# A change to a kernel

A Trainium2 kernel in raw Bass. Each change is traced through the code before it is run; then its result is given, and at the end why.

## The kernel

This version passes the check below. Parts that the changes do not touch are left out, as marked.

~~~python
from contextlib import ExitStack
from itertools import count
import concourse.bass as bass
from concourse import mybir
ALU = mybir.AluOpType
ACT = mybir.ActivationFunctionType
AX_X = mybir.AxisListType.X
F32 = mybir.dt.float32
BF16 = mybir.dt.bfloat16
I32 = mybir.dt.int32
U32 = mybir.dt.uint32
ds = bass.ds
P = 128
B = 2
T = 1024
D = 1024
NT = B * T // P
TT = T // P
# ... lines 19 to 38 left out
KEEP = 128
AIM = KEEP - 3.5
MASKED = -1e18
TAKEN = -3e38
SEG = TT * (TT + 1) // 2 * P
NS = 2 * (TT - 1)
PASSES = 5
# ... lines 46 to 48 left out
WIDE = 2.0 ** 116
ALL_KEPT = -1e17
FP8 = mybir.dt.float8e4
def off(i):
    return P * i * (i + 1) // 2
def chunks(n, size=BANK):
    return [(a, min(size, n - a)) for a in range(0, n, size)]
def over_tiles(eng, step, peeled=1):
# ... lines 57 to 62 left out
def inv_sqrt(nc, dve, x, x_half, tmp, y, steps=3):
    nc.vector.tensor_scalar(y.bitcast(I32), x.bitcast(I32), -0.5, float(0x5F3759DF), ALU.mult, ALU.add)
    dve.drain()
    for _ in range(steps):
# ... lines 67 to 72 left out
def layer_norm(nc, dve, x, stats, mv, rstd, out, gather=True):
# ... lines 74 to 79 left out
    v, v_half, tmp, y = (rstd[:, k:k + 1] for k in range(4))
# ... lines 81 to 85 left out
def token_map(nc, ids, embedding, compat, const, h_dram):
    with ExitStack() as ctx:
        sb = lambda n, s, d=F32: ctx.enter_context(nc.sbuf_tensor(n, s, d))
        ps = lambda n, s: ctx.enter_context(nc.psum_tensor(n, s, F32))
        sem = lambda n: ctx.enter_context(nc.semaphore(n))
# ... lines 91 to 103 left out
        shifted, exped, prob_ready = sem("t_shifted"), sem("t_exped"), sem("t_prob_ready")
        pT_done, pT_ready, pc_done, pc_ready = sem("t_pT_done"), sem("t_pT_ready"), sem("t_pc_done"), sem("t_pc_ready")
        map_done, h_ready, stored = sem("t_map_done"), sem("t_h_ready"), [sem(f"t_stored{k}") for k in range(4)]
        with nc.Block() as block:
            @block.gpsimd
            def _(pool):
# ... lines 110 to 117 left out
            def _(sp):
# ... lines 119 to 126 left out
            def _(dve):
# ... lines 128 to 130 left out
                nc.vector.tensor_tensor(prob[:, :, :], rows[:, :, :], top[:, :].unsqueeze(2).to_broadcast([P, NT, C]),
                                        ALU.subtract).then_inc(shifted, 1)
# ... lines 133 to 137 left out
                nc.vector.tensor_tensor(prob[:, :, :], rows[:, :, :], top[:, :].unsqueeze(2).to_broadcast([P, NT, C]),
                                        ALU.mult).then_inc(prob_ready, 1)
# ... lines 140 to 148 left out
            def _(pe):
                pe.wait_ge(const_in, 32)
                pe.wait_ge(prob_ready, 1)
# ... lines 152 to 169 left out
            def _(act):
# ... lines 171 to 179 left out
def wait_alone(eng, sem, value, met, met_value):
    if isinstance(value, int):
        eng.wait_ge(sem, value)
# ... lines 183 to 187 left out
def project(nc, tag, w_in, use, w_dram, const, h_dram, qk_dram, v_dram):
    with ExitStack() as ctx:
        sb = lambda n, s, d=F32: ctx.enter_context(nc.sbuf_tensor(tag + n, s, d))
        ps = lambda n, s: ctx.enter_context(nc.psum_tensor(tag + n, s, F32))
        sem = lambda n: ctx.enter_context(nc.semaphore(tag + n))
# ... lines 193 to 204 left out
        stats, mv, rstd = sb("stats", [P, 2, 12]), sb("mv", [P, 2, 2]), sb("rstd", [P, 2, 4])
# ... lines 206 to 219 left out
        with nc.Block() as block:
            @block.sync
            def _(sp):
# ... lines 223 to 242 left out
                def step(j, par):
# ... lines 244 to 259 left out
            def _(pe):
# ... lines 261 to 291 left out
                def step(j, par, first, last):
# ... lines 293 to 305 left out
            def _(act):
# ... lines 307 to 317 left out
                def step(j, par, first, last):
# ... lines 319 to 337 left out
            def _(pool):
                def step(j, par, first, last):
# ... lines 340 to 350 left out
                    nc.gpsimd.tensor_tensor(lo, x, mid, ALU.subtract).then_inc(parts_ready, 1)
# ... lines 352 to 359 left out
            def _(dve):
# ... lines 361 to 369 left out
                def rotate(j, par, n):
# ... lines 371 to 386 left out
                    nc.vector.tensor_tensor(rot[:, par, a:e], rot[:, par, a:e], half[:, n, 0:e - a],
                                            ALU.add).then_inc(rope_done, 1)
                def step(j, par, first, last):
# ... lines 390 to 406 left out
def load_queries_keys(sp, gi, q, k, qk_dram, arrived, wait=None):
# ... lines 408 to 417 left out
def load_values(sp, gi, v, v_dram, arrived, wait=None):
# ... lines 419 to 422 left out
    sp.dma_start(v, v_dram[:, ds(v_at, TT * DH)]).then_inc(arrived, 16)
# ... lines 424 to 435 left out
def wait_met(eng, sem, value):
    if not (isinstance(value, int) and value <= 0):
        eng.wait_ge(sem, value)
def attention(nc, const, qk_dram, v_dram, o_dram):
# ... lines 440 to 446 left out
    WIDE = TT + 1
# ... lines 448 to 461 left out
    with ExitStack() as ctx:
        sb = lambda n, s, d=F32: ctx.enter_context(nc.sbuf_tensor("a0_" + n, s, d))
        ps = lambda n, s: ctx.enter_context(nc.psum_tensor("a0_" + n, s, F32))
        sem = lambda n: ctx.enter_context(nc.semaphore("a0_" + n))
# ... lines 466 to 491 left out
        with nc.Block() as block:
            @block.sync
            def _(sp):
# ... lines 495 to 513 left out
            def _(pe):
                pe.wait_ge(const_ready, 1)
                def body(at, first, last):
# ... lines 517 to 565 left out
                    for s in range(STEPS):
                        turn(s)
                        if s + 2 < STEPS or not last:
# ... lines 569 to 571 left out
                    if last:
# ... lines 573 to 575 left out
            def _(pool):
                def body(at, first, last):
                    for u in range(UNITS):
                        wait_alone(pool, inv_ready, at(UNITS, u + 1), const_in, 32)
                        nc.gpsimd.tensor_copy(inv_wide[:, u % 2, :].rearrange("p (s c) -> p s c", c=DH),
                                              inv[:, u % 2, :].unsqueeze(2).to_broadcast([P, SPU, DH])).then_inc(wide_ready, 1)
                over_pairs(pool, body)
            @block.scalar
            def _(act):
                def body(at, first, last):
                    def exps(s):
# ... lines 587 to 590 left out
                        elif not first:
# ... lines 592 to 594 left out
                        nc.scalar.activation(prob[:, s % 2, 0:w], ps_s[:, s % 2, 0:w], ACT.Exp,
                                             bias=shift[:, s % 4:s % 4 + 1],
                                             accum_out=total[:, u % 2, j:j + 1]).then_inc(exp_done, 1)
# ... lines 598 to 611 left out
                    for s in range(STEPS):
                        if s + 1 < STEPS or not last:
# ... lines 614 to 617 left out
                    if last:
# ... lines 619 to 621 left out
            def _(dve):
# ... lines 623 to 625 left out
                def body(at, first, last):
# ... lines 627 to 644 left out
                    def normalise(u):
                        x = u % UNITS // UPG
                        high, low = PAIRED[u % UPG]
                        dve.wait_ge(invT_ready, at(UNITS, u + 1))
                        nc.vector.tensor_tensor(
                            o[:, x, :].rearrange("p (i c) -> p i c", c=P)[:, low:high + 1:high - low, :],
                            ps_o[:, u % 2, 0:2 * P].rearrange("p (i c) -> p i c", c=P),
                            invT[:, u % 2, :].rearrange("p (i c) -> p i c", c=P), ALU.mult).then_inc(o_ready, 1)
                    if first:
                        maxima(0)
                    for s in range(STEPS):
                        if s + 1 < STEPS or not last:
# ... lines 657 to 660 left out
                        if s % SPU == 3 and not (first and s < SPU):
                            normalise(s // SPU - 1)
                    if last:
                        invert(UNITS - 1)
                        normalise(UNITS - 1)
                over_pairs(dve, body)
def kept_attention(nc, const, qk_dram, v_dram, o_dram):
    PAIRS = B * H // 2
    PPG = G // 2
    TILES = [(m, i) for m in range(2) for i in range(TT)]
    RANKED = [(m, i) for m, i in TILES if i]
# ... lines 672 to 677 stand in the diff
        sem = lambda n: ctx.enter_context(nc.semaphore("a1_" + n))
        ident, bias_f = sb("ident", [P, P]), sb("bias_f", [P, P])
        ident_b, bias_b = sb("ident_b", [P, P], BF16), sb("bias_b", [P, P], BF16)
        table = sb("table", [P, 3, NS])
        iota, bits = sb("iota", [P, 8]), sb("bits", [P, NS])
        q, k, v = sb("q", [P, 2, G, T], BF16), sb("k", [P, 2, T], BF16), sb("v", [P, TT * DH])
        x = sb("x", [P, 2, 2 * SEG])
# ... lines 685 to 697 stand in the diff
        ends = sb("ends", [P, 2, NS])
        span, new, open_ = sb("span", [P, 2, NS]), sb("new", [P, NS]), sb("open", [P, NS], I32)
        over, equal, gap = sb("over", [P, NS]), sb("equal", [P, NS]), sb("gap", [P, NS])
        rank, nine = sb("rank", [P, NS]), sb("nine", [P, NS, 9])
        hot, pick = sb("hot", [P, NS, 8]), sb("pick", [P, NS, 8])
        limit, follow = sb("limit", [P, NS]), sb("follow", [P, NS])
        fail, marked = sb("fail", [P, NS]), sb("marked", [P, NS])
# ... lines 705 to 711 left out
        t_ready, signs_done = sem("t_ready"), sem("signs_done")
        exp_done, prob_ready = sem("exp_done"), sem("prob_ready")
# ... lines 714 to 716 left out
        def ps_seg(m, i):
            return m * SEG + off(i)
        def stages(s):
            return dict(score=s + 1 < PAIRS, search=0 <= s < PAIRS, keep=0 <= s - 1 < PAIRS, value=0 <= s - 2 < PAIRS)
        ALL = dict(score=True, search=True, keep=True, value=True)
# ... lines 722 to 730 left out
        def share(seq, part, parts):
            return seq[len(seq) * part // parts:len(seq) * (part + 1) // parts]
        with nc.Block() as block:
            @block.sync
            def _(sp):
                sp.dma_start(ident[:, :], const["ident"]).then_inc(const_in, 16)
                sp.dma_start(bias_f[:, :], const["causal"]).then_inc(const_in, 16)
                sp.dma_start(table[:, :, :], const["search"].rearrange("p (a n) -> p a n", a=3)).then_inc(const_in, 16)
# ... lines 739 to 742 left out
                def load_next(g):
                    load_queries_keys(sp, g + 1, q[:, :, :, :], k[:, :, :], qk_dram, qk_in,
                                      lambda: wait_alone(sp, s_done, g * (4 * TT) + 4 * TT, const_in, 80))
# ... lines 746 to 760 left out
            def _(pe):
                pe.wait_ge(const_ready, 1)
                def slot(s, par, st):
                    def scores(n):
# ... lines 765 to 767 left out
                        if not (isinstance(s, int) and s < 0 and n < 2):
                            pe.wait_ge(x_ready, (s + 1) * (2 * TT) + (n - 1))
# ... lines 770 to 777 left out
                    def turn(n, m, i, a, w):
                        if n >= 2:
                            pe.wait_ge(probT_ready, (s - 2) * TURNED + (n - 1))
                        for c in range(0, w, P):
                            at = ps_seg(m, i) + a + c
# ... lines 783 to 791 left out
                    def values(n):
                        m, i = TILES[n]
                        strip, c = (2 * m + i // 4) * DH, i % 4 * P
                        last = [c for c in CH if c[1:3] == (m, i)][-1][0]
                        pe.wait_ge(probT_ready, (s - 2) * TURNED + (last + 2))
# ... lines 797 to 801 left out
                    if st["value"]:
                        if par == 0:
                            pe.wait_ge(v_in, (s - 2) * 8 + 16)
                        pe.wait_ge(prob_ready, (s - 2) * NS + NS)
# ... lines 806 to 808 left out
                        for n in range(2 * TT):
# ... lines 810 to 814 left out
                        values(2 * TT - 1)
                    if st["score"]:
                        for n in range(2 * TT):
# ... lines 818 to 820 left out
            def _(act):
                def slot(s, par, st):
                    def evac(n, m, i, a, w):
                        tile = TILES.index((m, i))
                        act.wait_ge(turn_done, (s - 2) * TURNED + (n + 2))
                        nc.scalar.copy(probT[:, tile % 2, a:a + w], ps_t[:, (n + 1) % 3, 0:w]).then_inc(probT_ready, 1)
                    def inverse_evac():
# ... lines 828 to 834 stand in the diff
                    def evacs(step):
                        if st["value"]:
                            for k, c in enumerate(CH):
                                if min(after[k], EVAC_PASSES * NS - 1) == step:
                                    if k == 0:
                                        inverse_evac()
                                    evac(*c)
                    def count(p):
                        if p == 0:
                            act.drain()
# ... lines 845 to 853 stand in the diff
                                evacs(p * NS + n)
                        ins.then_inc(signs_done, 1)
                        evacs(p * NS + NS - 1)
                    def exps(n, y):
                        m, i = TILES[n]
                        at, w = ps_seg(m, i), (i + 1) * P
                        if i:
                            ins = nc.scalar.activation(prob[:, y, at:at + w], x[:, y, at:at + w], ACT.Exp,
                                                       bias=shift[:, y, n:n + 1])
                        else:
                            ins = nc.scalar.activation(prob[:, y, at:at + w], x[:, y, at:at + w], ACT.Exp,
                                                       bias=shift[:, y, n:n + 1], accum_out=total[:, y, n:n + 1])
                        ins.then_inc(exp_done, 1)
                    EXPS = {2: range(0, 6), 3: range(6, 11), 4: range(11, 2 * TT)}
                    for p in range(PASSES):
                        if st["search"]:
                            count(p)
                        else:
                            for n in range(NS):
                                evacs(p * NS + n)
                        if st["search"] and p in EXPS:
                            if p == 2 and st["value"]:
                                act.wait_ge(turn_done, (s - 2) * TURNED + TURNED)
                            for n in EXPS[p]:
                                exps(n, par)
                over_slots(act, slot)
            @block.vector
            def _(dve):
                dve.wait_ge(const_in, 80)
                nc.vector.tensor_copy(ident_b[:, :], ident[:, :])
                nc.vector.tensor_copy(bias_b[:, :], bias_f[:, :]).then_inc(const_ready, 1)
# ... lines 885 to 890 stand in the diff
                dve.drain()
                for z in range(2):
                    for c in (2, 4):
                        nc.vector.tensor_copy(state[:, z, c, :], aim)
# ... lines 895 to 914 stand in the diff
                        dve.drain()
# ... lines 916 to 922 stand in the diff
                            nc.vector.scalar_tensor_tensor(out=bracket[:, z, end, 0, :], in0=dev[:, :],
                                                           scalar=way * 2 * REACH, in1=t0, op0=ALU.mult, op1=ALU.add)
                    def narrow(p):
                        low = bracket[:, par, 0, :, :]
                        dve.wait_ge(signs_done, s * PASSES + (p + 1))
                        nc.vector.tensor_tensor(miss, state[:, par, 3, :], aim, ALU.subtract)
                        nc.vector.tensor_tensor(side[:, :, :], state[:, par, 3:5, :], state[:, par, 2:4, :], ALU.is_lt)
                        if p == PASSES - 2:
                            nc.vector.tensor_scalar(bracket[:, par, :, 1, :], bracket[:, par, :, 1, :], FADE, None, ALU.mult)
                        dve.drain()
                        nc.vector.copy_predicated(bracket[:, par, :, :, :], side[:, :, :].unsqueeze(2).to_broadcast([P, 2, 2, NS]),
                                                  state[:, par, 0:2, :].unsqueeze(1).to_broadcast([P, 2, 2, NS]))
                        nc.vector.tensor_tensor(gap[:, :], miss, miss, ALU.mult)
                        if p == 0:
                            nc.vector.tensor_tensor(new[:, :], miss, dev[:, :], ALU.mult)
                            dve.drain()
                            nc.vector.tensor_scalar(open_[:, :], gap[:, :], CLOSE ** 2, None, ALU.is_gt)
                            nc.vector.tensor_tensor(new[:, :], new[:, :], t, ALU.add)
                        else:
                            dve.drain()
                            nc.vector.tensor_tensor(span[:, :, :], low, bracket[:, par, 1, :, :], ALU.subtract)
                            nc.vector.tensor_scalar(open_[:, :], gap[:, :], CLOSE ** 2, None, ALU.is_gt)
                            dve.drain()
                            nc.vector.reciprocal(rs[:, :], span[:, 1, :])
                            nc.vector.tensor_tensor(new[:, :], span[:, 0, :], low[:, 1, :], ALU.mult)
                            dve.drain()
                            nc.vector.tensor_tensor(new[:, :], new[:, :], rs[:, :], ALU.mult)
                            dve.drain()
                            nc.vector.tensor_tensor(new[:, :], low[:, 0, :], new[:, :], ALU.subtract)
                        dve.drain()
                        nc.vector.copy_predicated(t, open_[:, :], new[:, :]).then_inc(t_ready, 1)
                    def rank_steps(n, r):
                        m, i = RANKED[n]
# ... lines 956 to 962 stand in the diff
                    def rank_some(mine):
                        todo = [rank_steps(n, k % 2) for k, n in enumerate(mine)]
                        for c in range(len(mine) + 1 if todo else 0):
                            for d in (1, 0):
                                if 0 <= c - d < len(mine):
                                    todo[c - d][d]()
# ... lines 969 to 974 stand in the diff
                        nc.vector.tensor_scalar(rank[:, :], off_aim, 0.5, KEEP - AIM, ALU.mult, ALU.add)
                        nc.vector.scalar_tensor_tensor(out=equal[:, :], in0=over[:, :], scalar=2.0 / WIDE,
                                                       in1=off_aim, op0=ALU.mult, op1=ALU.subtract)
                        dve.drain()
                        nc.vector.tensor_tensor(hot[:, :, :], iota[:, :].unsqueeze(1).to_broadcast([P, NS, 8]),
                                                rank[:, :].unsqueeze(2).to_broadcast([P, NS, 8]), ALU.is_equal)
                        dve.drain()
                        nc.vector.tensor_tensor(pick[:, :, :], hot[:, :, :], nine[:, :, 0:8], ALU.mult)
                        dve.drain()
                        nc.vector.tensor_reduce(limit[:, :], pick[:, :, :], AX_X, ALU.add)
                        nc.vector.tensor_tensor(hot[:, :, :], hot[:, :, :], nine[:, :, 1:9], ALU.mult)
                        dve.drain()
                        nc.vector.tensor_reduce(follow[:, :], hot[:, :, :], AX_X, ALU.add)
# ... lines 988 to 990 left out
                        nc.vector.scalar_tensor_tensor(out=fail[:, :], in0=equal[:, :], scalar=0.5 - 2 * AIM,
                                                       in1=fail[:, :], op0=ALU.is_ge, op1=ALU.max)
                        dve.drain()
                        nc.vector.scalar_tensor_tensor(out=marked[:, :], in0=fail[:, :], scalar=1.0, in1=bits[:, :],
                                                       op0=ALU.mult, op1=ALU.mult, accum_out=code[:, 0:1])
                        nc.vector.copy_predicated(limit[:, :], fail[:, :].bitcast(I32), everything[:, :].to_broadcast([P, NS]))
# ... lines 997 to 1004 left out
                    def select_exactly(n):
                        m, i = RANKED[n]
                        at, w = ps_seg(m, i), (i + 1) * P
# ... lines 1008 to 1019 left out
                        nc.vector.copy_predicated(x[:, y, at:at + w], lost, floor[:, :].to_broadcast([P, w]))
                        dve.drain()
                    def keep(r):
                        m, i = RANKED[r]
                        n = TILES.index((m, i))
                        at, w = ps_seg(m, i), (i + 1) * P
                        return nc.vector.scalar_tensor_tensor(out=prob[:, y, at:at + w], in0=x[:, y, at:at + w],
                                                              scalar=limit[:, r:r + 1], in1=prob[:, y, at:at + w],
                                                              op0=ALU.is_ge, op1=ALU.mult,
                                                              accum_out=total[:, y, n:n + 1])
                    def fetch(n):
                        m, i = TILES[n]
                        at, w = ps_seg(m, i), (i + 1) * P
                        dve.wait_ge(s_done, (s + 1) * (2 * TT) + (n + 1))
                        nc.vector.tensor_scalar(x[:, y, at:at + w], ps_s[:, n % 2, 0:w], 1.0, None, ALU.mult, ALU.max,
                                                accum_out=top[:, y, n:n + 1]).then_inc(x_ready, 1)
                    def normalise():
                        dve.wait_ge(pv_done, (s - 2) * (2 * TT) + 2 * TT)
                        dve.wait_ge(probT_ready, (s - 2) * TURNED + 1)
                        if not (isinstance(s, int) and s == 2):
                            dve.wait_ge(o_out, (s - 2) * 32)
                        nc.vector.tensor_tensor(o[:, :], ps_o[:, :], invT[:, :], ALU.mult).then_inc(o_ready, 1)
                    def invert():
# ... lines 1043 to 1045 left out
                        nc.vector.tensor_copy(inv_wide[:, :].rearrange("p (j q c) -> p j q c", j=4, q=4),
                                              inv[:, :].rearrange("p (q j) -> p j q", j=4).unsqueeze(3).to_broadcast(
                                                  [P, 4, 4, DH])).then_inc(inv_ready, 1)
                    def exact_where_needed():
                        dve.reg_load(which, failing[:, :])
                        with dve.If_ne(which, 0):
# ... lines 1052 to 1055 left out
                            for n in range(NS):
                                dve.reg_alu(this, which, 1 << n, ALU.bitwise_and)
                                with dve.If_ne(this, 0):
                                    select_exactly(n)
                                    if n in KEEPS[2]:
                                        keep(n)
                                dve.nop()
                        dve.nop()
                        dve.drain()
# ... lines 1065 to 1071 stand in the diff
                            rank_some(RANKS[p])
# ... lines 1073 to 1091 stand in the diff
                        if st["search"] and p < PASSES - 1:
                            narrow(p)
                            dve.drain()
                which, this = dve.alloc_register("which"), dve.alloc_register("this")
                over_slots(dve, slot)
def mixture(nc, tag, w_in, use, wo_dram, ar_dram, b_dram, base_dram, bias_dram, const, h_dram, o_dram, out_dram, turned):
    top2 = base_dram is not None
    AR = ER + NE
    with ExitStack() as ctx:
        sb = lambda n, s, d=F32: ctx.enter_context(nc.sbuf_tensor(tag + n, s, d))
        ps = lambda n, s: ctx.enter_context(nc.psum_tensor(tag + n, s, F32))
        sem = lambda n: ctx.enter_context(nc.semaphore(tag + n))
# ... lines 1104 to 1115 left out
        stats, mv, rstd = sb("stats", [P, 12]), sb("mv", [P, 2]), sb("rstd", [P, 4])
# ... lines 1117 to 1119 left out
        expd, best, at, at_f = sb("expd", [P, NE]), sb("best", [P, 8]), sb("at", [P, 8], U32), sb("at_f", [P, 2])
# ... lines 1121 to 1131 left out
        with nc.Block() as block:
            @block.sync
            def _(sp):
# ... lines 1135 to 1156 left out
                def step(j, par):
# ... lines 1158 to 1165 left out
                with sp.Fori(0, NT // 2 - 1) as r:
                    for c in (0, 1):
                        step(r * 2 + c, c)
# ... lines 1169 to 1173 left out
            def _(pe):
# ... lines 1175 to 1229 left out
                def step(j, par, first, last):
                    if not first:
                        low_transpose(j - 1)
                    if not last and not turned:
# ... lines 1234 to 1236 left out
                    if not last:
# ... lines 1238 to 1243 left out
                    if not last:
# ... lines 1245 to 1251 left out
                over_tiles(pe, step, 3)
# ... lines 1253 to 1255 left out
            def _(act):
                def evac(j, done, to, ready):
                    act.wait_ge(done, j + 1)
                    for a, n in chunks(D):
                        m = nc.scalar.copy(to[:, a:a + n], ps_t[:, a:a + n])
# ... lines 1261 to 1272 left out
                def step(j, par, first, last):
# ... lines 1274 to 1278 left out
                    nc.scalar.activation(expd[:, :], logit[:, :], ACT.Exp, bias=neg[:, :],
                                         accum_out=total[:, :]).then_inc(exp_done, 1)
# ... lines 1281 to 1288 left out
            def _(dve):
# ... lines 1290 to 1302 left out
                def route(j, par):
# ... lines 1304 to 1311 left out
                    nc.vector.tensor_scalar(neg[:, :], top[:, :], -1.0, None, ALU.mult).then_inc(neg_ready, 1)
# ... lines 1313 to 1339 left out
                    nc.vector.tensor_tensor(low[:, :].rearrange("p (e r) -> p e r", r=R),
                                            ps_a[:, 0:ER].rearrange("p (e r) -> p e r", r=R),
                                            mix[:, :].unsqueeze(2).to_broadcast([P, NE, R]),
                                            ALU.mult).then_inc(low_ready, 1)
                def finish(j, par):
# ... lines 1345 to 1350 left out
                    nc.vector.tensor_tensor(y[:, par, :], ps_y[:, :], h[:, par, :], ALU.add).then_inc(y_ready, 1)
                def step(j, par, first, last):
# ... lines 1353 to 1361 left out
def last_mixture(nc, tag, w_in, use, wo_dram, ar_dram, b_dram, bias_dram, const, h_dram, o_dram, out_dram, turned):
    AR = ER + NE
    RING = 4
    with ExitStack() as ctx:
        sb = lambda n, s, d=F32: ctx.enter_context(nc.sbuf_tensor(tag + n, s, d))
        ps = lambda n, s: ctx.enter_context(nc.psum_tensor(tag + n, s, F32))
        sem = lambda n: ctx.enter_context(nc.semaphore(tag + n))
# ... lines 1369 to 1374 left out
        stats, mv, rstd = sb("stats", [P, 12]), sb("mv", [P, 2]), sb("rstd", [P, 4])
# ... lines 1376 to 1387 left out
        with nc.Block() as block:
            @block.sync
            def _(sp):
# ... lines 1391 to 1418 left out
            def _(pe):
                def out_transposes(j):
# ... lines 1421 to 1423 left out
                    elif j:
# ... lines 1425 to 1429 left out
                def out_project(j):
# ... lines 1431 to 1435 left out
                    for c, (a, n) in enumerate(chunks(D)):
# ... lines 1437 to 1493 left out
            def _(act):
                def evac(j, done, to, ready):
                    act.wait_ge(done, j + 1)
                    for a, n in chunks(D):
                        m = nc.scalar.copy(to[:, a:a + n], ps_t[:, a:a + n])
# ... lines 1499 to 1512 left out
                def weigh(j):
                    act.wait_ge(neg_ready, j + 1)
                    nc.scalar.activation(expd[:, :], logit[:, :], ACT.Exp, bias=neg[:, :],
                                         accum_out=total[:, :]).then_inc(exp_done, 1)
# ... lines 1517 to 1528 left out
            def _(dve):
                def residual(j):
                    dve.wait_ge(h_in[j % RING], landed(j))
                    x = h[:, j % RING, :]
                    for n, (a, w) in enumerate(chunks(D)):
                        dve.wait_ge(wo_done, j * 2 + (n + 1))
                        nc.vector.tensor_tensor(x[:, a:a + w], ps_wo[:, a:a + w], x[:, a:a + w],
                                                ALU.add).then_inc(added, 1)
                        dve.drain()
                        nc.vector.bn_stats(stats[:, 6 * n:6 * n + 6], x[:, a:a + w])
                    if j:
                        dve.wait_ge(hT_done, j)
                    layer_norm(nc, dve, x, stats[:, :], mv[:, :], rstd[:, :], hn[:, :], False).then_inc(hn_ready, 1)
                def route(j):
                    dve.wait_ge(a_done, j + 1)
                    nc.vector.tensor_tensor(logit[:, :], ps_a[:, ER:AR], bias[:, 0:NE], ALU.add)
# ... lines 1545 to 1549 left out
                    nc.vector.tensor_scalar(mix[:, :], expd[:, :], inv[:, :], LORA * NE, ALU.mult, ALU.mult)
# ... lines 1551 to 1553 left out
                    nc.vector.tensor_tensor(low[:, :].rearrange("p (e r) -> p e r", r=R),
                                            ps_a[:, 0:ER].rearrange("p (e r) -> p e r", r=R),
                                            mix[:, :].unsqueeze(2).to_broadcast([P, NE, R]),
                                            ALU.mult).then_inc(low_ready, 1)
                def finish(j):
# ... lines 1559 to 1561 left out
                    nc.vector.tensor_tensor(y[:, j % 2, :], ps_y[:, :], h[:, j % RING, :], ALU.add).then_inc(y_ready, 1)
# ... lines 1563 to 1571 left out
def constants():
    import numpy as np
    from math import erf, sqrt
    inv_freq = (np.float32(1.0) / np.float32(10000.0) ** (np.arange(HALF, dtype=np.float32) / np.float32(HALF)))
    ang = np.arange(T, dtype=np.float32)[:, None] * inv_freq[None, :].astype(np.float32)
    cos, sin = np.cos(ang), np.sin(ang)
    rope = np.concatenate([cos, cos, -sin, sin], axis=1).astype(np.float32)
    rope = rope.reshape(TT, P, 2 * DH).transpose(1, 0, 2).reshape(P, TT * 2 * DH)
    rope = np.concatenate([rope * np.float32(SCALE), rope], axis=1)
    causal = np.where(np.arange(P)[None, :] > np.arange(P)[:, None], MASKED, 0.0).astype(np.float32)
    row = np.arange(P)[:, None]
    tile = np.tile(np.arange(1, TT), 2)[None, :]
    keys = tile * P + row + 1
    share = np.clip(1 - AIM / keys, 0.02, 0.98)
    low, high = np.full(share.shape, -4.0), np.full(share.shape, 4.0)
    for _ in range(40):
        z = (low + high) / 2
        under = np.vectorize(lambda a: (1 + erf(a / sqrt(2))) / 2)(z) < share
# ... lines 1590 to 1596 stand in the diff
    return {"ident": np.eye(P, dtype=np.float32), "rope": np.ascontiguousarray(rope), "causal": causal,
            "search": np.ascontiguousarray(search), "bits": np.ascontiguousarray(bits), "iota": np.ascontiguousarray(iota)}
def build(nc, t, out, const):
    dram = lambda n, s, d=F32: nc.dram_tensor(n, s, d, kind="Internal").ap()
    h0, h1 = dram("h0", (B * T, D)), dram("h1", (B * T, D))
    qk0, v0, o0 = dram("qk0", (SPLITS * QK, B * T), BF16), dram("v0", (P, HKV * NT * DH)), dram("o0", (D, B * T))
    qk1, v1, o1 = dram("qk1", (SPLITS * QK, B * T), BF16), dram("v1", (P, HKV * NT * DH)), dram("o1", (D, B * T))
# ... lines 1604 to 1612 left out
def kernel(**inputs):
    import numpy as np
    import concourse.bacc as bacc
    from concourse.bass_utils import run_bass_kernel_spmd as run
    x = {k: np.asarray(v) for k, v in inputs.items()}
    arrays = {
# ... lines 1619 to 1621 left out
        "wqkv0": np.concatenate([x["L0_attn_Wq"], x["L0_attn_Wk"], x["L0_attn_Wv"]], axis=1),
        "wo0": x["L0_attn_Wo"],
        "ar0": np.concatenate([x["L0_ffn_A"].reshape(ER, D), x["L0_ffn_W_router"]], axis=0).T,
# ... lines 1625 to 1627 left out
        "wqkv1": np.concatenate([x["L1_attn_Wq"], x["L1_attn_Wk"], x["L1_attn_Wv"]], axis=0).T,
        "wo1": x["L1_attn_Wo"].T,
        "ar1": np.concatenate([x["L1_ffn_A"].reshape(ER, D), x["L1_ffn_Wr"]], axis=0).T,
# ... lines 1631 to 1636 left out
    for group, aps in ((arrays, taps), (consts, tabs)):
        for name, a in group.items():
            a = np.ascontiguousarray(a)
# ... lines 1640 to 1645 left out
~~~

## The check

Each version is built for the chip and then run in the instruction-level simulator with its race detector on. The run must end, and the outputs must be finite and agree with the reference within bounds. A version can fail by a data race, a semaphore race, a deadlock, NaN or inf, wrong values, a read of memory that it has not written, or a refusal by the build. The simulator fills memory that was never written with NaN and refuses most reads of bytes that still belong to an earlier tile.

## Change 1, to the kernel above

~~~diff
--- before.py
+++ after.py
@@ -672,6 +672,8 @@
     CH = [(n, m, i, a, w) for n, (m, i, a, w) in enumerate(
         (m, i, a, w) for m, i in TILES for a, w in chunks((i + 1) * P))]
     NC = len(CH)
+    SHORT = [n for n, (m, i) in enumerate(RANKED) if i == 1]
+    SHORT_W = 2 * P
     with ExitStack() as ctx:
         sb = lambda n, s, d=F32: ctx.enter_context(nc.sbuf_tensor("a1_" + n, s, d))
         ps = lambda n, s: ctx.enter_context(nc.psum_tensor("a1_" + n, s, F32))
@@ -685,13 +687,13 @@
         prob = sb("prob", [P, 2, 2 * SEG])
         probT = sb("probT", [P, 2, T])
         o = sb("o", [P, BANK])
-        sign, last = sb("sign", [P, SEG], FP8), sb("last", [P, 2 * SEG], FP8)
+        sign, last = sb("sign", [P, SEG + P], FP8), sb("last", [P, 2 * SEG], FP8)
         below = sb("below", [P, 2, T])
         top, shift = sb("top", [P, 2, 2 * TT]), sb("shift", [P, 2, 2 * TT])
         total, inv = sb("total", [P, 2, 2 * TT]), sb("inv", [P, 2 * TT])
         inv_wide, invT = sb("inv_wide", [P, BANK]), sb("invT", [P, BANK])
-        stats, mv = sb("stats", [P, NS, 6]), sb("mv", [P, NS, 2])
-        var, var_h, tmp, rs, dev = (sb(n, [P, NS]) for n in ("var", "var_h", "tmp", "rs", "dev"))
+        stats, two = sb("stats", [P, NS, 6]), sb("two", [P, 1])
+        var, var_h, tmp, rs, dev, mean2 = (sb(n, [P, NS]) for n in ("var", "var_h", "tmp", "rs", "dev", "mean2"))
         state = sb("state", [P, 2, 5, NS])
         bracket = sb("bracket", [P, 2, 2, 2, NS])
         side = sb("side", [P, 2, NS], I32)
@@ -828,7 +830,7 @@
                         act.wait_ge(turn_done, (s - 2) * TURNED + 1)
                         nc.scalar.copy(invT[:, :], ps_t[:, 0, :]).then_inc(probT_ready, 1)
                     EVAC_PASSES, BETWEEN = 2, 40
-                    counted = [sum(2 + i for _, i in (RANKED * EVAC_PASSES)[:k]) + BETWEEN * (k // NS)
+                    counted = [sum(2 + i for _, i in (RANKED * EVAC_PASSES)[:k] if i > 1) + BETWEEN * (k // NS)
                                for k in range(EVAC_PASSES * NS + 1)]
                     moved = [sum(c[4] for c in CH[:k]) for k in range(NC)]
                     after = [sum(f * moved[-1] < g * counted[-1] for f in counted[1:]) for g in moved]
@@ -845,9 +847,11 @@
                         wait_alone(act, t_ready, s * PASSES + (p + 1), const_in, 80)
                         for n, (m, i) in enumerate(RANKED):
                             at, w = ps_seg(m, i), (i + 1) * P
-                            if n == TT - 1:
-                                act.drain()
-                            to = last[:, at:at + w] if p == PASSES - 1 else sign[:, off(i):off(i) + w]
+                            if n in SHORT:
+                                if n:
+                                    act.drain()
+                                continue
+                            to = last[:, at:at + w] if p == PASSES - 1 else sign[:, off(i) + P:off(i) + P + w]
                             ins = nc.scalar.activation(to, x[:, par, at:at + w], ACT.Sign, scale=-1.0, saturate=False,
                                                        bias=state[:, par, 0, n:n + 1], accum_out=state[:, par, 3, n:n + 1])
                             if n < NS - 1:
@@ -885,6 +889,7 @@
                 nc.vector.memset(code[:, :], 0.0)
                 nc.vector.memset(floor[:, :], MASKED)
                 nc.vector.memset(everything[:, :], ALL_KEPT)
+                nc.vector.memset(two[:, :], 2.0)
                 quantile, per_sign, aim = (table[:, k_, :] for k_ in range(3))
                 nc.vector.memset(ends[:, 0, :], -2 * BEND * REACH)
                 nc.vector.memset(ends[:, 1, :], 2 * BEND * REACH)
@@ -895,20 +900,34 @@
                 def slot(s, par, st):
                     y = 1 - par
                     t, miss = state[:, par, 0, :], state[:, par, 1, :]
+                    def count_short(p):
+                        dve.drain()
+                        for n in SHORT:
+                            m, i = RANKED[n]
+                            at = ps_seg(m, i)
+                            xs, tn = x[:, par, at:at + SHORT_W], state[:, par, 0, n:n + 1]
+                            if p < PASSES - 1:
+                                nc.vector.scalar_tensor_tensor(out=sign[:, m * SHORT_W:(m + 1) * SHORT_W], in0=xs, scalar=tn,
+                                                               in1=two[:, :].to_broadcast([P, SHORT_W]), op0=ALU.is_lt,
+                                                               op1=ALU.mult, saturate=False,
+                                                               accum_out=state[:, par, 3, n:n + 1])
+                            else:
+                                nc.vector.tensor_scalar(last[:, at:at + SHORT_W], xs, tn, 0.5, ALU.is_lt, ALU.subtract,
+                                                        saturate=False)
+                    def gather(n, z):
+                        m, i = RANKED[n]
+                        at = ps_seg(m, i)
+                        step = 1 if i == 1 else 2 if i < 4 else 4
+                        nc.vector.bn_stats(stats[:, n, :], x[:, z, at:at + i * P:step])
                     def start(z):
                         t0 = state[:, z, 0, :]
                         dve.drain()
-                        for n, (m, i) in enumerate(RANKED):
-                            at = ps_seg(m, i)
-                            step = 1 if i == 1 else 2 if i < 4 else 4
-                            nc.vector.bn_stats(stats[:, n, :], x[:, z, at:at + i * P:step])
+                        nc.vector.scalar_tensor_tensor(out=var[:, :], in0=stats[:, :, 2], scalar=1e-20, in1=stats[:, :, 5],
+                                                       op0=ALU.add, op1=ALU.add)
+                        nc.vector.tensor_tensor(mean2[:, :], stats[:, :, 1], stats[:, :, 4], ALU.add)
                         nc.vector.tensor_scalar(shift[:, z, :], top[:, z, :], -1.0, None, ALU.mult)
                         dve.drain()
-                        for n in range(NS):
-                            nc.vector.bn_aggr(mv[:, n, :], stats[:, n, :])
-                        dve.drain()
-                        nc.vector.tensor_scalar(var[:, :], mv[:, :, 1], 1e-20, None, ALU.add)
-                        nc.vector.tensor_scalar(var_h[:, :], mv[:, :, 1], 1e-20, -0.5, ALU.add, ALU.mult)
+                        nc.vector.tensor_scalar(var_h[:, :], var[:, :], -0.5, None, ALU.mult)
                         dve.drain()
                         inv_sqrt(nc, dve, var[:, :], var_h[:, :], tmp[:, :], rs[:, :], 1)
                         nc.vector.tensor_tensor(dev[:, :], var[:, :], rs[:, :], ALU.mult)
@@ -916,7 +935,8 @@
                         nc.vector.tensor_tensor(tmp[:, :], dev[:, :], quantile, ALU.mult)
                         nc.vector.tensor_copy(bracket[:, z, :, 1, :], ends[:, :, :])
                         dve.drain()
-                        nc.vector.tensor_tensor(t0, tmp[:, :], mv[:, :, 0], ALU.add).then_inc(t_ready, 1)
+                        nc.vector.scalar_tensor_tensor(out=t0, in0=mean2[:, :], scalar=0.5, in1=tmp[:, :], op0=ALU.mult,
+                                                       op1=ALU.add).then_inc(t_ready, 1)
                         nc.vector.tensor_tensor(dev[:, :], dev[:, :], per_sign, ALU.mult)
                         dve.drain()
                         for end, way in ((0, 1), (1, -1)):
@@ -956,7 +976,7 @@
                         at, w = ps_seg(m, i), (i + 1) * P
                         return (
                             lambda: nc.vector.scalar_tensor_tensor(out=below[:, r, 0:w], in0=last[:, at:at + w],
-                                                                   scalar=WIDE, in1=x[:, y, at:at + w], op0=ALU.mult,
+                                                                   scalar=2 * WIDE if n in SHORT else WIDE, in1=x[:, y, at:at + w], op0=ALU.mult,
                                                                    op1=ALU.min, accum_out=over[:, n:n + 1]),
                             lambda: nc.vector.max(nine[:, n, 1:9], below[:, r, 0:w]),
                         )
@@ -969,6 +989,10 @@
                             dve.drain()
                     def choose():
                         off_aim = state[:, y, 1, :]
+                        nc.vector.tensor_scalar(state[:, y, 3, SHORT[0]:SHORT[1] + 1:SHORT[1] - SHORT[0]],
+                                                over[:, SHORT[0]:SHORT[1] + 1:SHORT[1] - SHORT[0]], 2 / WIDE, 2.0 * SHORT_W,
+                                                ALU.mult, ALU.add)
+                        dve.drain()
                         nc.vector.tensor_tensor(off_aim, state[:, y, 3, :], aim, ALU.subtract)
                         nc.vector.tensor_copy(nine[:, :, 0], state[:, y, 0, :])
                         dve.drain()
@@ -1065,7 +1089,10 @@
                     RANKS = [range(0, TT - 1), range(TT - 1, NS), (), (), ()]
                     KEEPS = [(), (), range(0, TT - 1), range(TT - 1, NS - 2), range(NS - 2, NS)]
                     FETCHES = [(), (), range(0, 4), range(4, 12), range(12, 2 * TT)]
+                    GATHERS = [(), (), (), range(0, 3), range(3, NS - 4)]
                     def part(p):
+                        if st["search"]:
+                            count_short(p)
                         if st["keep"]:
                             if p == 0:
                                 wait_alone(dve, signs_done, s * PASSES, const_in, 80)
@@ -1073,19 +1100,34 @@
                             if p == 2:
                                 choose()
                                 dve.wait_ge(exp_done, (s - 1) * (2 * TT) + 2 * TT)
-                            for r in KEEPS[p]:
+                        keeps, fetches = KEEPS[p] if st["keep"] else (), FETCHES[p] if st["score"] else ()
+                        gathers = GATHERS[p] if st["score"] else ()
+                        if p == 2:
+                            for r in keeps:
                                 keep(r).then_inc(prob_ready, 1)
-                            if p == 2:
+                            if keeps:
                                 exact_where_needed()
                             dve.drain()
-                        if st["score"]:
-                            for n in FETCHES[p]:
+                            for n in fetches:
                                 fetch(n)
-                        if p == 2 and st["value"]:
-                            normalise()
+                            if st["value"]:
+                                normalise()
+                        elif p > 2:
+                            for k in range(max(len(keeps), len(fetches))):
+                                if k == len(keeps):
+                                    dve.drain()
+                                for r in keeps[k:k + 1]:
+                                    keep(r).then_inc(prob_ready, 1)
+                                for n in fetches[k:k + 1]:
+                                    fetch(n)
+                                for n in share(gathers, k, 4) if k < 4 else ():
+                                    gather(n, y)
                         if p == 4 and st["keep"]:
                             invert()
                         if p == 4 and st["score"]:
+                            dve.drain()
+                            for n in range(NS - 4, NS):
+                                gather(n, y)
                             start(y)
                     for p in range(PASSES):
                         part(p)
@@ -1590,7 +1632,9 @@
         low, high = np.where(under, z, low), np.where(under, high, z)
     slope = keys * np.exp(-z * z / 2) / np.sqrt(2 * np.pi)
     columns = (tile + 1) * P + 0.0 * row
-    search = np.stack([z, -0.5 / slope, columns - 2 * AIM], axis=1)
+    samples = np.tile([i * P / (1 if i == 1 else 2 if i < 4 else 4) for i in range(1, TT)], 2)[None, :]
+    aim = np.where(tile == 1, 2 * columns, columns) - 2 * AIM
+    search = np.stack([z / np.sqrt(samples), -0.5 / slope / np.sqrt(samples), aim], axis=1)
     search = search.reshape(P, 3 * NS).astype(np.float32)
     iota = np.broadcast_to(np.arange(16, dtype=np.float32), (P, 16))
     bits = np.broadcast_to(2.0 ** np.arange(NS, dtype=np.float32), (P, NS))
~~~

### Trace

1. Hunks in order.
- Constants: `SHORT` and `SHORT_W = 256`.
- Buffers: `sign` grows by 128 bytes, `mv` goes (112 bytes), `two` and `mean2` arrive.
- ACT `counted`: terms with i = 1 are dropped.
- ACT `count`: ranked tiles in `SHORT` now `continue`; the other `sign` offsets move up by P.
- DVE setup: `memset(two)`.
- DVE: `count_short` and `gather` are added, and `start` uses raw `bn_stats` fields.
- `rank_steps`: `2 * WIDE` for short tiles.
- `choose`: rebuilds `state[:, y, 3, ...]` for the short tiles.
- `part`: keeps, fetches and gathers are interleaved.
- Table: quantile, slope and aim are rescaled.

2. `SHORT`. T = 1024 and P = 128 give TT = 8 and NS = 14. `RANKED` is m = 0, i = 1..7 at n = 0..6, then m = 1, i = 1..7 at n = 7..13. `SHORT` is [0, 7]. The strided slice `SHORT[0]:SHORT[1] + 1:7` picks exactly 0 and 7.

3. `sign` layout. SEG = 36 * 128 = 4608. The short halves occupy 0..255 and 256..511. The first ACT tile starts at off(2) + P = 384 + 128 = 512. The last ends at 3584 + 128 + 1024 = 4736 = SEG + P. DVE and ACT regions are disjoint and in bounds. Growth is small; no space sum is made here.

4. ACT schedule of evacuations. `evacs(step)` runs chunk k when `min(after[k], EVAC_PASSES * NS - 1) == step`. The new loop has `if n in SHORT: ... continue` ahead of `evacs(p * NS + n)`. In a search slot, steps 0, 7, 14 and 21 are therefore never offered in passes 0 and 1. Does any chunk carry one of those numbers?

5. `counted` by hand. k = 0: 0; k = 1: 0, since i = 1 is dropped; k = 2: 4; k = 3: 9; ... k = 7: 39; k = 8: 39; k = 14: 78 + 40 = 118; k = 15: 118; k = 21: 157; k = 22: 157. `after` counts entries of `counted[1:]` strictly below a threshold. Entries 7 and 8 are equal, so the count jumps from 6 to 8 and 7 cannot occur. Likewise 14 and 21 cannot occur. For any g > 0, entry 1 (value 0) is below the threshold, so `after` is at least 1.

6. The case g = 0. `moved[0]` is the empty sum, 0. The test is `f * moved[-1] < 0`, false for every f, the zero entry included. So `after[0] = 0`, and chunk 0 belongs to step 0. In a search slot p = 0, n = 0 hits `continue`, and `evacs(0)` is not called. No later call has step 0: the trailing one is `evacs(p * NS + NS - 1)`, whose smallest value is 13. The plain `evacs` loop stands only in the `else` branch, for slots without search. Both `inverse_evac()`, guarded by `if k == 0`, and `evac(*CH[0])` are lost.

7. Which slots have both search and value? `search=0 <= s < PAIRS` and `value=0 <= s - 2 < PAIRS`, so s = 2 is the first when PAIRS is above 2. H is not printed. The code has an explicit `if p == 2 and st["value"]` inside `st["search"]`, which fits such slots existing.

8. Increments of `probT_ready` in slot 2. Expected: one from `inverse_evac` plus one per chunk. Each m has four one-chunk tiles (i = 0..3, up to 512 wide) and four two-chunk tiles (i = 4..7), so NC = 24 and the full count is 25. With step 0 lost, ACT gives 23.

9. Tracing PE at s = 2. `turn(0)` and `turn(1)` have no `probT_ready` wait, so `turn_done` can reach 3 with the inverse turn. ACT `evac(1)` waits for 3 and runs: `probT_ready` = 1. `turn(2)` waits for 1. `values(0)` waits for `last + 2` = 2. The lines that interleave turns and values are partly left out. If `values(0)` follows the turns of tile 1, it needs `evac(2)`, which waits `turn_done` >= 4, which `turn(2)` behind it on PE must give: a cycle at once. With more look-ahead PE goes further, but not past the end.

10. The printed tail is `values(2 * TT - 1)`. Tile 15's last chunk is 23, so it waits `probT_ready >= 25` while at most 23 can arrive in this slot. PE stops. ACT's next evacuations belong to slot 3, where `evac(1)` needs `turn_done >= TURNED + 3` from the stopped PE. DVE `normalise` needs `pv_done >= 16`, which `values(15)` never completes. No one supplies the missing two increments, on any schedule.

11. Does anything race before that? `turn(n)` waits for n - 1, now met by `evac(n - 1)` rather than `evac(n - 2)`. That is a later evacuation, so the banks of `ps_t` rotate with at least the old margin. With look-ahead, `values(0)` could read a `probT` strip that chunk 0 never filled, which would be an unwritten read. That depends on the unseen lines and is secondary.

12. `count_short`. It reads `x[:, par]` and `t`, both DVE-written before a drain, and writes `state[:, par, 3, n]` for n = 0 and 7 only, which ACT now skips. `narrow` waits `signs_done`, then its `is_lt` and subtract read row 3; the short values were issued earlier on DVE, with `dve.drain()` or many instructions between in `part` for p >= 2. For p = 0 and 1 without keep, whether a drain separates the last short count from `miss` depends on how the simulator treats a same-engine accumulator read; the semaphore wait alone does not order it. This remains a possible weaker fault.

13. Arithmetic of the short count. Row 3 is 2 * below, aim is 2 * columns - 2 * AIM, so miss = 2 * AIM - 2 * above, the same as with signs. In the last pass ±0.5 times `2 * WIDE` gives ±WIDE as before; `choose` forms -2 * above + 512. It agrees.

14. `gather` after `fetch`. Pass 3 gathers ranks 0..2, tiles 1..3, fetched in pass 2. Pass 4 gathers 3..9, tiles 4..7 and 9..11, fetched in pass 3; ranks 10..13 follow a drain. `share(gathers, k, 4)` covers k = 0..3, and the fetch counts are 8 and 4. Keeps in pass 3 touch tiles 9..13 while fetches 4..8 run; tile 9 is fetched only after the drain at k = 5. The squares sums in `start` match the 1/sqrt(samples) table. These close.

15. Forecast. The certain fault is the lost step 0: `after[0] = 0` meets `continue` at n = 0, leaving `probT_ready` two short in slot 2, and PE, ACT and DVE wait for ever. The same-engine question of step 12 and the unwritten strip of step 11 are only possible. A hang is expected.

Verdict before the run: it deadlocks (chance of passing: 4 in 100).

### Result

The version failed with a data race.

~~~text
RaceCondition: Single-core race (core 0)
READ(a1_state) without proper synchronization with prior op WRITE(a1_state) which is DVE instruction #2571, but this READ is only synchronized with DVE instructions through #2570.
Prior Instruction I-13947 : DVE TensorScalarPtr out=[dt.float8e4@a1_sign_set:[[4736, 128], [1, 256]], dt.float32@a1_state_set+42:[[140, 128], [1, 1]]] in=[dt.float32@a1_x_set+128:[[18432, 128], [1, 256]], dt.float32@a1_state_set:[[140, 128], [1, 1]], dt.float32@a1_two_set:[[1, 128], [0, 256]]] op0=AluOpType.is_lt reverse0=False op1=AluOpType.mult reverse1=False apply_transpose=False is_tensor_scalar_addr=False is_scalar_tensor_tensor=True is_tensor_tensor_scan=False negate_second_output=False 
Current Instruction I-13950 : DVE TensorTensor wait:S[a1_signs_done]>=1 out=[dt.float32@a1_state_set+14:[[140, 128], [1, 14]]] in=[dt.float32@a1_state_set+42:[[140, 128], [1, 14]], dt.float32@a1_table_set+28:[[42, 128], [1, 14]]] op=AluOpType.subtract 
~~~

## Trying a fix

Step 12 found it: `count_short` writes `a1_state_set+42` (#2571, row 3, rank 0), and the `miss` subtract in `narrow` reads that row, synchronised only through #2570. The call of `invert` can also follow undrained keeps when `score` is off; whether `invert` itself drains first stands in left-out lines. Step 6's lost `evacs(0)` is mended too.

~~~diff
--- before.py
+++ after.py
@@ -851,4 +851,5 @@
                                 if n:
                                     act.drain()
+                                evacs(p * NS + n)
                                 continue
                             to = last[:, at:at + w] if p == PASSES - 1 else sign[:, off(i) + P:off(i) + P + w]
@@ -946,4 +947,5 @@
                         low = bracket[:, par, 0, :, :]
                         dve.wait_ge(signs_done, s * PASSES + (p + 1))
+                        dve.drain()
                         nc.vector.tensor_tensor(miss, state[:, par, 3, :], aim, ALU.subtract)
                         nc.vector.tensor_tensor(side[:, :, :], state[:, par, 3:5, :], state[:, par, 2:4, :], ALU.is_lt)
@@ -1124,4 +1126,5 @@
                                     gather(n, y)
                         if p == 4 and st["keep"]:
+                            dve.drain()
                             invert()
                         if p == 4 and st["score"]:
~~~

The drain in `narrow` orders both short counts before `miss` and `side` in every pass. The drain before `invert` covers slots where the interleaved loop ends at `k == len(keeps)`. Calling `evacs` before `continue` restores chunk 0 and the inverse; steps 7, 14 and 21 stay empty, so nothing moves twice. No buffer or semaphore count grows. Left-out lines and the new numerics carry the remaining risk. Chance of passing: 85 in 100.

The patched version passed the check.

The run confirms that the three hunks together pass, though not on a chip. The drain in `narrow` cures the reported race. The drain before `invert` is unproven: it rests on left-out lines 1043 to 1045. Where slots keep and score, `if k == len(keeps)` already drains the keeps. The `evacs` hunk was not tested alone either.

## Why change 1 failed

The deciding rule comes from the message: a DVE read counts as ordered after an earlier DVE write only through a drain or a semaphore wait that covers that write. Before the change ACT made every count, so the wait for `signs_done` covered the whole row that `narrow` reads; it says nothing of DVE's own counts.

On the chip the outcome is unclear. The Trainium skill's VectorE page reports stale same-engine reads after an unsynchronised write, but says that one intervening op removes them. The n = 7 count stands between the n = 0 count and the read, while no compute op follows the n = 7 count. The ACT work behind `signs_done` probably outlasts it, but nothing guarantees that (not run).

The trace in hindsight. Step 12 rightly said that the semaphore wait alone does not order the counts, yet left them as "a possible weaker fault". In slot 0 `part(0)` has no keep work and so no drain after `count_short`, and that slot comes long before slot 2, so step 15 ranked the faults wrongly. Its "many instructions between" is no protection by the check's rule: in pass 3 with keeps but no fetches, `k == len(keeps)` never holds and `part` reaches no drain.

The lost step 0 of steps 6 to 10 follows from the code (hang not run); in the patched version `evacs(p * NS + n)` precedes `continue`. Step 10 is wrong that ACT reaches slot 3: `values(0)` follows `turn(1)`, so ACT stops at `evac(2)` in pass 0 of slot 2 and never raises `signs_done` for that pass. DVE then stops in `narrow(0)`, not in `normalise`, the only place step 10 names. Step 11 miscounts too: before the loss, n - 1 was met by `evac(n - 3)`, not `evac(n - 2)`. Its unwritten read, repeated in step 15, does not follow either: by step 9's own count `values(0)` waits for two, the second increment comes from `evac(2)`, and that copy has already filled columns 0 to 383 of the same strip, `tile % 2` = 0, with tile 2's data. Tile 0 would get wrong values there, not unwritten ones.

To carry over. When a write that DVE reads moves from ACT to DVE, check that the reader has a drain or a wait covering DVE's own writes, since the old ACT semaphore no longer covers them. Trace the first slot, where optional work with its drains is absent, before ranking a fault in a later slot.
